# A change to a kernel

A Trainium2 kernel in raw Bass. Each change is traced through the code before it is run; then its result is given, and at the end why.

## The inputs

The reference program's inputs, by name, type and shape:

~~~text
x: float32 [8, 2048, 64]
adj: int32 [2048, 2048]
L0_gnn_W_w: float32 [64, 64]
L0_gnn_W_b: float32 [64]
L0_gnn_a: float32 [128, 2048]
L1_gnn_Wh: float32 [4, 64, 64]
L1_gnn_bh: float32 [4, 64]
L1_gnn_Wo: float32 [64, 256]
L1_gnn_bo: float32 [64]
L1_gnn_gamma: float32 [64]
L1_gnn_beta: float32 [64]
~~~

## The kernel

This version passes the check below. Parts that the changes do not touch are left out, as marked.

~~~python
from contextlib import ExitStack, contextmanager
import concourse.bass as bass
from concourse import mybir
ALU = mybir.AluOpType
ACT = mybir.ActivationFunctionType
AX = mybir.AxisListType
F32 = mybir.dt.float32
F16 = mybir.dt.float16
BF16 = mybir.dt.bfloat16
I32 = mybir.dt.int32
U32 = mybir.dt.uint32
P = 128
B, N, D = 8, 2048, 64
H = 4
NT = N // P
BD = B * D
BANK = 512
SCALE = 32768.0
MASKED_SCORE = 1e16
EPS = 1e-5
LAYER1 = B * H
INSTANCES = LAYER1 + B
OPERAND_DMAS = 6
G = 4
UNITS = B * NT // G
FINISH_STEPS = 42
FLUSH = 5
HALF = NT // 2 * D
def build(nc, x, adj, w0, b0, a, wh, bh, wo, bo, gamma, beta, out):
    ctx = ExitStack()
    with ctx:
        def sb(name, shape, dt):
            return ctx.enter_context(nc.sbuf_tensor(name, shape, dt))
        def dram(name, shape, dt):
            return nc.dram_tensor(name, shape, dt, kind="Internal").ap()
        made = {}
        def sem(name):
            if name not in made:
                made[name] = ctx.enter_context(nc.semaphore(name))
            return made[name]
# ... lines 41 to 46 left out
        ident = sb("ident", [P, P], F32)
        ident16 = sb("ident16", [P, P], BF16)
# ... lines 49 to 58 left out
        q_head = operands[:, 0]
        q_tail = operands[:, 1]
        k_both = operands[:, 2]
        v_parts = sb("v_parts", [P, 2, NT * P], F16)
        scores = sb("scores", [P, 2, N], F32)
        probs = sb("probs", [P, 2, N], F32)
        probsT = sb("probsT", [P, 2, 2, 4, BANK], F16)
        probsT_hi, probsT_lo = probsT[:, 0], probsT[:, 1]
        mask_slot = sb("mask_slot", [P, 2, N], BF16)
        outs = sb("outs", [P, 2, NT * D], F32)
# ... lines 69 to 71 left out
        neg_max = sb("neg_max", [P, 2], F32)
# ... lines 73 to 81 left out
        h32 = mask_slot[:, :, :].rearrange("p u n -> p (u n)").bitcast(F32)
        aT = probsT[:, 1].rearrange("p a k n -> p (a k n)").bitcast(F32).rearrange("p (t f) -> p t f", t=NT)
        a_work = (work, h32.rearrange("p (k n) -> p k n", k=4))
        w_nat = scratch[:, 0:7 * D]
        small = sb("small", [P, 4, NT], F32)
        stats = sb("stats", [P, 3, NT // 2], F32)
        turned = probsT[:, :, :, :, :].rearrange("p a b k n -> p a (b k n)")
        full = turned[:, :, 0:3 * 2 * BANK].bitcast(F32).rearrange("p u (k n) -> p u k n", k=3)
        lead = turned[:, :, 0:3 * 2 * BANK].bitcast(BF16).rearrange("p u (k n w) -> p u k n w", k=3, w=2)[:, :, :, :, 1]
        last_hi = turned[:, :, 3 * 2 * BANK:3 * 2 * BANK + BANK]
        rest = mask_slot[:, :, :].bitcast(F16).rearrange("p u (k n) -> p u k n", k=4)
        ps = ctx.enter_context(nc.psum_tensor("ps", [P, 8, BANK], F32))
        block = ctx.enter_context(nc.Block())
        def pair(ap):
            return ap.rearrange("p (b c) -> p b c", c=D)
        def attention(first, last, eng, step, peeled=2):
            def apart(instance, parity, tiles, fresh):
                for t in tiles:
                    def tile(lag, t=t):
                        if t >= lag:
                            return parity, t - lag
                        return None if fresh else (1 - parity, NT + t - lag)
                    step((instance - LAYER1) * NT + t, t % 2, instance, t, parity, tile)
            def head(instance, parity, fresh=False):
                apart(instance, parity, range(2), fresh)
            def body(instance, parity, fresh=False):
                apart(instance, parity, range(2, peeled), fresh)
                with strided(eng, peeled, NT, 2) as t:
                    for u in range(2):
                        step((instance - LAYER1) * NT + t + u, u, instance, t + u, parity, lambda lag: (parity, t + u - lag))
# ... lines 112 to 121 left out
        def unrolled(eng, step):
            def run(i, p, fresh=False):
                for t in range(NT):
                    def back(lag, t=t):
                        if t >= lag:
                            return i, p, t - lag
                        return None if fresh else (i - 1, 1 - p, NT + t - lag)
                    step(i * NT + t, i, t, p, back)
            run(0, 0, True)
            with eng.Fori(0, LAYER1 // 2 - 1) as r:
                run(r * 2 + 1, 1)
                run(r * 2 + 2, 0)
            run(LAYER1 - 1, 1)
            for t in range(NT, NT + FLUSH):
                step((LAYER1 - 1) * NT + t, LAYER1, t, 0, lambda lag: (LAYER1 - 1, 1, t - lag) if t - lag < NT else None)
        @contextmanager
        def strided(eng, first, end, by):
            with eng.Fori(first // by, end // by) as i:
                yield i * by
        def col(ap, i, w=1):
            return ap[:, i * w:(i + 1) * w] if isinstance(i, int) else ap[:, bass.ts(i, w)]
        def gate(eng, name):
            eng.sem_inc(sem(f"{name}_gate"), 1)
        def since(eng, s, n):
            if not (isinstance(n, int) and n <= 0):
                eng.wait_ge(s, n)
        def stage16(buffer, u, at, n):
            return buffer[:, u, at // 2:(at + n) // 2].bitcast(F16)
        def x_parts(u):
            return stage16(scores, u, 0, G * P).rearrange("p (s k c) -> p s k c", s=G, k=2)
        def xT_parts(u):
            return stage16(scores, u, G * P, G * P)
        def z_in(u):
            return stage16(scores, u, 0, H * G * P)
        def zT_parts(u):
            return stage16(scores, u, H * G * P // 2 * 2, H * G * P)
        def h_parts(u):
            return stage16(probs, u, 0, H * G * P)
        def hT_parts(u):
            return stage16(probs, u, H * G * P, H * G * P)
        def banks16(bank, n):
            return ps[:, bank:bank + n, :].rearrange("p a n -> p (a n)").bitcast(F16)
        def outs_free(eng, instance):
            since(eng, sem("outs_taken"), instance - 1)
        def units(eng, step):
            step(0, 0)
            step(1, 1)
            with strided(eng, 2, UNITS - 2, 2) as k:
                for u in range(2):
                    step(k + u, u)
            step(UNITS - 2, 0)
            step(UNITS - 1, 1)
        def within(k):
            return not isinstance(k, int) or 0 <= k < UNITS
        ones16 = k_both[:, 1, 0:P]
        TURN_BANK = (4, 5, 6, 5)
        BANK_OF = ((4, 5, 6, 4), (6, 5, 4, 6))
        MIDDLE = (5, 4)
        PLACE = ((0, 1, 2), (0, 2, 1))
        def out_slot(tt):
            return ps[:, 7, tt % 8 * D:(tt % 8 + 1) * D]
        def value_sum(u):
            return scores[:, u, N // 2:N]
        def value_parts(u):
            return outs[:, u, :].bitcast(F16)
        def products(u):
            return ps[:, 2 + 2 * u:4 + 2 * u, :].rearrange("p a n -> p (a n)").rearrange("p (s h d) -> p s h d", s=G, h=H)
        def by_tiles(parts, part):
            return parts.rearrange("p (h s k d) -> p s h k d", h=H, s=G, k=2)[:, :, :, part, :]
        def tile_part(u, part):
            return h_parts(u)[:, 0:G * P].rearrange("p (s k d) -> p s k d", s=G, k=2)[:, :, part, :]
        def stores(k, u):
            return (k - u) * 8
        def half_x1(c):
            return col(xs, c, HALF)
        def half_out(b, half):
            return out[b].rearrange("(p t) c -> p (t c)", t=NT)[:, half * HALF:(half + 1) * HALF]
        def finish(eng, c, u, half, name):
            last = name == "last"
            n = 1 if last else c + 1
# ... lines 202 to 205 left out
            def grid(ap):
                return ap.rearrange("p (t c) -> p t c", c=D)
            def over_features(ap):
                return ap.rearrange("p (t o) -> p t o", o=1).to_broadcast([P, NT // 2, D])
            def row(k):
                return rows[:, k:k + 1, :].to_broadcast([P, NT // 2, D])
            steps = []
            def then(instruction):
                steps.append(1)
                instruction.then_inc(sem(f"{name}_step"), 1)
                eng.wait_ge(sem(f"{name}_step"), len(steps) if last else c * FINISH_STEPS + len(steps))
                gate(eng, name)
            def signal(what, instruction, n):
                instruction.then_inc(sem(f"{name}_{what}"), 1)
                eng.wait_ge(sem(f"{name}_{what}"), n)
                gate(eng, name)
            def total(v, k):
                if last:
                    then(eng.tensor_reduce(stats[:, k, :], grid(v), AX.X, ALU.add))
                    return
                w, v, s = D // 2, grid(v), grid(squares)
                while w:
                    o = s[:, :, 0:w] if w > 1 else stats[:, k, :].rearrange("p (t o) -> p t o", o=1)
                    then(eng.tensor_tensor(o, v[:, :, 0:w], v[:, :, w:2 * w], ALU.add))
                    v, w = s, w // 2
# ... lines 231 to 258 left out
        def _(sp):
# ... lines 260 to 271 left out
            def load_adj(t, u):
                sp.dma_start(adj_slot[:, u, :],
                             adj.rearrange("(p t) m -> p (t m)", t=NT)[:, bass.ts(t, N)]).then_inc(sem(f"adj_loaded{u}"), 16)
# ... lines 275 to 300 left out
            def load_part(i, parity, k):
                s = sem(f"operands{parity}")
                if k == 5:
                    sp.dma_start(v_parts[:, parity, :], h_d[:, i, :] if isinstance(i, int) else h_d[:, bass.ds(i, 1), :]).then_inc(s, 16)
                    return
                to, half, part, rows_ = ((q_head, 0, 0, D), (q_tail, 0, 1, D), (k_both, 0, 0, P), (q_head, 1, 0, D), (q_tail, 1, 1, D))[k]
                at = i * P + part * D
                sp.dma_start(to[half * D:half * D + rows_, parity, :],
                             hT_d[at:at + rows_, :] if isinstance(i, int) else hT_d[bass.ds(at, rows_), :]).then_inc(s, 16)
            for i in range(2):
                for k in range(OPERAND_DMAS):
                    load_part(i, i, k)
            def step(g, u, instance, t, parity, tile):
                if t is None:
                    return
                if not (isinstance(g, int) and g == 0):
                    sp.wait_ge(sem("l2_masked1"), g)
                    gate(sp, "sp")
                sp.dma_start(mask_slot[:, 1 - u, :], col(mask, (t + 1) % NT, N)).then_inc(sem(f"mask_staged{1 - u}"), 16)
                k = t - 2 if isinstance(t, int) else OPERAND_DMAS
                if 0 <= k < OPERAND_DMAS and more(instance):
# ... lines 322 to 325 left out
            def more(instance):
                return not isinstance(instance, int) or instance not in (0, LAYER1 - 1, LAYER1, INSTANCES - 1)
            def store_z(i):
                sp.wait_ge(sem("outs_taken"), i + 1)
                gate(sp, "sp")
                sp.dma_start(z_d[:, i, :] if isinstance(i, int) else z_d[:, bass.ds(i, 1), :], z_parts).then_inc(sem("z_stored"), 16)
            def layer1_step(g, i, t, p, back):
                if t == 3 and not isinstance(i, int):
                    sp.wait_ge(sem("weighed"), i * NT)
                    gate(sp, "sp")
                    for k in range(OPERAND_DMAS):
                        load_part(i + 1, 1 - p, k)
                if t == 5 and not (isinstance(i, int) and i == 0):
                    store_z(i - 1)
            unrolled(sp, layer1_step)
            store_z(LAYER1 - 1)
            sp.wait_ge(sem("z_stored"), 16 * LAYER1)
            def load_z(b, j):
                sp.dma_start(z_in(j % 2).rearrange("p (h n) -> p h n", h=H),
                             z_d[:, b * H:(b + 1) * H, j * G * P:(j + 1) * G * P] if isinstance(b, int) else
                             z_d[:, bass.ts(b, H), j * G * P:(j + 1) * G * P]).then_inc(sem(f"z_in{j % 2}"), 16)
# ... lines 347 to 369 left out
            for i in range(2):
                for k in range(OPERAND_DMAS):
                    load_part(LAYER1 + i, i, k)
            sp.dma_start(mask_slot[:, 0, :], mask[:, 0:N]).then_inc(sem("mask_staged0"), 16)
            attention(LAYER1, INSTANCES, sp, step, 2 + OPERAND_DMAS)
            sp.wait_ge(sem("mask_staged0"), 16 * (B * NT // 2 + 1))
# ... lines 376 to 379 left out
        def _(pool):
# ... lines 381 to 390 left out
            pool.tensor_copy(ident16[:, :], ident[:, :]).then_inc(sem("pool_const"), 1)
            pool.tensor_copy(ident_h[:, :], ident[:, :]).then_inc(sem("pool_const"), 1)
            pool.wait_ge(sem("x_loaded"), 16 * B)
            with strided(pool, 0, NT, 2) as t:
# ... lines 395 to 405 left out
            def part_step(k, u):
                since(pool, sem("p1_xT"), k - 1)
                gate(pool, "pool")
                x1 = col(xs, k, G * D).rearrange("p (s c) -> p s c", s=G)
                pool.tensor_copy(x_parts(u)[:, :, 0, :], x1).then_inc(sem("x1_hi"), 1)
                pool.wait_ge(sem("x1_hi"), k + 1)
                gate(pool, "pool")
                pool.tensor_tensor(x_parts(u)[:, :, 1, :], x1, x_parts(u)[:, :, 0, :], ALU.subtract).then_inc(sem("x1_lo"), 1)
            def value_step(k, u):
                pool.wait_ge(sem("p1_value"), k + 1)
                gate(pool, "pool")
                since(pool, sem(f"h_stored{u}"), stores(k, u))
                gate(pool, "pool")
                v = value_sum(u).rearrange("p (s h d) -> p s h d", s=G, h=H)
                pool.tensor_copy(by_tiles(value_parts(u), 0), v).then_inc(sem("p1_value_hi"), 1)
                pool.wait_ge(sem("p1_value_hi"), k + 1)
                gate(pool, "pool")
                pool.tensor_tensor(by_tiles(value_parts(u), 1), v, by_tiles(value_parts(u), 0), ALU.subtract).then_inc(sem("p1_value_lo"), 1)
            def p1_step(k, u):
                part_step(k, u)
                if within(k - 2):
                    value_step(k - 2, u)
            units(pool, p1_step)
            value_step(UNITS - 2, 0)
            value_step(UNITS - 1, 1)
            def remainder(q, place, u, g, source):
                pool.wait_ge(sem(source), g - 1)
                gate(pool, "pool")
                if q == 0:
                    since(pool, sem("weighed"), g - 3)
                    gate(pool, "pool")
                pool.tensor_tensor(rest[:, u, q, :], full[:, u, place, :], lead[:, u, place, :], ALU.subtract).then_inc(sem(f"part_lo{q}"), 1)
            def split_z(i, p, k):
                n = i * 4 + k + 1
                z = outs[:, p, k * 4 * D:(k + 1) * 4 * D].rearrange("p (t d) -> p t d", t=4)
                parts = z_parts.rearrange("p (t k d) -> p t k d", t=NT, k=2)[:, k * 4:(k + 1) * 4]
                inverses = row_inv[:, p, k * 4:(k + 1) * 4].rearrange("p (t o) -> p t o", o=1).to_broadcast([P, 4, D])
                pool.wait_ge(sem("z_leaky"), n)
                gate(pool, "pool")
                pool.wait_ge(sem("inverse"), n)
                gate(pool, "pool")
                pool.tensor_tensor(z, z, inverses, ALU.mult).then_inc(sem("z_scaled"), 1)
                pool.wait_ge(sem("z_scaled"), n)
                gate(pool, "pool")
                if k == 0:
                    since(pool, sem("z_stored"), i * 16)
                    gate(pool, "pool")
                pool.tensor_copy(parts[:, :, 0, :], z).then_inc(sem("z_hi"), 1)
                pool.wait_ge(sem("z_hi"), n)
                gate(pool, "pool")
                pool.tensor_tensor(parts[:, :, 1, :], z, parts[:, :, 0, :], ALU.subtract).then_inc(sem("outs_taken" if k == 3 else "z_lo"), 1)
            def layer1_step(g, i, t, p, back):
                u = t % 2
                if back(2):
                    remainder(0, 0, u, g, "first_copied")
                    remainder(1, PLACE[u][1], u, g, "mid_copied")
                    remainder(2, PLACE[u][2], u, g, "mid_copied")
                if back(5) and back(5)[2] % 4 == 3:
                    split_z(back(5)[0], back(5)[1], back(5)[2] // 4)
            unrolled(pool, layer1_step)
            def half_batch(b, u, half):
                c = 2 * b + half
                pool.wait_ge(sem("l2_out_copied"), b * NT + (half + 1) * (NT // 2))
                pool.wait_ge(sem("l2_inverse"), b * NT + (half + 1) * (NT // 2))
                gate(pool, "pool")
                finish(pool, c, u, half, "f")
                pool.dma_start(half_out(b, half), half_x1(c)).then_inc(sem("out_stored"), 16)
            pool.wait_ge(sem("z_stored"), 16 * LAYER1)
            with strided(pool, 0, B - 2, 2) as b:
# ... lines 475 to 485 left out
        def _(pe):
# ... lines 487 to 525 left out
                    def products(t, hi, lo, start, stop):
                        for j in range(4):
                            m = mask[:, bass.ds(t * N + (sweep + u) * (4 * P) + j * P, P)]
                            pe.matmul(ps[:, 4 * u + j, :], m, hi, start=start, stop=False)
                            last = pe.matmul(ps[:, 4 * u + j, :], m, lo, start=False, stop=stop)
                        return last
# ... lines 532 to 538 left out
            def turn_x1(k, u):
                since(pe, sem("x1_lo"), k + 1)
                since(pe, sem("p1_xT_copied"), k - 1)
                for s in range(G):
                    last = pe.transpose(banks16(u, 1)[:, s * P:(s + 1) * P],
                                        x_parts(u).rearrange("p s k c -> p s (k c)")[:, s, :], ident_h[:, :])
                last.then_inc(sem("p1_xT"), 1)
            def turn_h(k, u):
                pe.wait_ge(sem("p1_lo"), k + 1)
                since(pe, sem("p1_hT_a"), k)
                since(pe, sem("p1_hT_b"), k)
                for c in range(H * G):
                    last = pe.transpose(banks16(6, 2)[:, c * P:(c + 1) * P], h_parts(u)[:, c * P:(c + 1) * P], ident_h[:, :])
                last.then_inc(sem("p1_hT"), 1)
            def p1_step(k, u):
                pe.wait_ge(sem("p1_xT_copied"), k + 1)
                since(pe, sem("p1_lo"), k - 1)
                for s in range(G):
                    o = ps[:, 2 + 2 * u + s // 2, (s % 2) * H * D:(s % 2 + 1) * H * D]
                    for part in range(2):
                        last = pe.matmul(o, xT_parts(u)[:, s * P:(s + 1) * P], w16[:, 0, part, :], start=(part == 0), stop=(part == 1))
                last.then_inc(sem("p1_h"), 1)
                if within(k + 1):
                    turn_x1(k + 1, 1 - u)
                if within(k - 1):
                    turn_h(k - 1, 1 - u)
# ... lines 565 to 569 left out
                def half(c):
                    since(pe, sem(f"l2_masked{c}"), g)
                    for q in range(2):
                        o = ps[:, 2 * c + q, :]
                        w = slice((2 * c + q) * BANK, (2 * c + q + 1) * BANK)
                        k = col(k_both[:, parity], t, P)
                        pe.matmul(o, k, q_head[:, parity, w], start=True, stop=False)
                        last = pe.matmul(o, k, q_tail[:, parity, w], start=False, stop=True)
                    last.then_inc(sem(f"l2_scores{c}"), 1)
                new, old = tile(1), tile(2)
                def turn(q, slot):
                    for j in range(4):
                        c = 4 * q + j
                        last = pe.matmul(ps[:, TURN_BANK[q], j * P:(j + 1) * P], probs[:, slot, c * P:(c + 1) * P], ident[:, :],
                                         start=(j == 0), stop=(j == 3), is_transpose=True, skip_group_check=True)
                    last.then_inc(sem(f"l2_turned{q}"), 1)
                def weigh(q, lag):
                    pe.wait_ge(sem(f"l2_part_lo{q}"), g - lag + 1)
                    slot, held = (u - lag) % 2, tile(lag)[0]
                    for j in range(4):
                        c = 4 * q + j
                        w, v, v_tail = slice(j * P, (j + 1) * P), slice(c * P, c * P + D), slice(c * P + D, (c + 1) * P)
                        hi, lo = probsT_hi[:, slot, q, w], probsT_lo[:, slot, q, w]
                        pe.matmul(ps[:, 7, 0:D], hi, v_parts[:, held, v], start=(c == 0), stop=False)
                        pe.matmul(ps[:, 7, 0:D], hi, v_parts[:, held, v_tail], start=False, stop=False)
                        last = pe.matmul(ps[:, 7, 0:D], lo, v_parts[:, held, v], start=False, stop=(c == NT - 1))
                    return last
# ... lines 597 to 621 left out
            def layer1_step(g, i, t, p, back):
                u = t % 2
                live = t < NT
                turning = back(2)
                if live and t == 0:
                    pe.wait_ge(sem(f"operands{p}"), (i - p) * (8 * OPERAND_DMAS) + 16 * OPERAND_DMAS)
                for c in range(2):
                    if live:
                        since(pe, sem(f"masked{c}"), g)
                        for b in (2 * c, 2 * c + 1):
                            w = slice(b * BANK, (b + 1) * BANK)
                            for rows_ in (q_head, q_tail):
                                scored = pe.matmul(ps[:, b, :], k_both[:, p, t * P:(t + 1) * P], rows_[:, p, w],
                                                   start=(rows_ is q_head), stop=(rows_ is q_tail))
                        scored.then_inc(sem(f"scores{c}"), 1)
                    for b in (2 * c, 2 * c + 1):
                        if not turning:
                            continue
                        if b == 0:
                            pe.wait_ge(sem("exp_done"), g - 1)
                            since(pe, sem("mid_copied"), g - 2)
                        if b == 2:
                            since(pe, sem("part_lo3"), g - 2)
                        if b == 3:
                            pe.wait_ge(sem("first_copied"), g - 1)
                        for j in range(4):
                            key = (4 * b + j) * P
                            flipped = pe.matmul(ps[:, BANK_OF[u][b], j * P:(j + 1) * P], probs[:, u, key:key + P], ident[:, :],
                                                start=(j == 0), stop=(j == 3), is_transpose=True, skip_group_check=True)
                        flipped.then_inc(sem(f"turned{b}"), 1)
                if back(3):
                    old, held, tt = back(3)
                    if tt % 4 == 0:
                        since(pe, sem("out_copied"), old * 4 + tt // 4)
                    for q in range(4):
                        pe.wait_ge(sem(f"part_lo{q}"), g - 2)
                        for j in range(4):
                            w, c = slice(j * P, (j + 1) * P), 4 * q + j
                            v, v_tail = slice(c * P, c * P + D), slice(c * P + D, (c + 1) * P)
                            hi = last_hi[:, 1 - u, w] if q == 3 else lead[:, 1 - u, PLACE[1 - u][q], w]
                            pe.matmul(out_slot(tt), hi, v_parts[:, held, v], start=(c == 0), stop=False)
                            pe.matmul(out_slot(tt), hi, v_parts[:, held, v_tail], start=False, stop=False)
                            added = pe.matmul(out_slot(tt), rest[:, 1 - u, q, w], v_parts[:, held, v], start=False, stop=(c == NT - 1))
                    added.then_inc(sem("weighed"), 1)
            unrolled(pe, layer1_step)
            def turn_z(k, u):
                pe.wait_ge(sem(f"z_in{u}"), (k - u) * 8 + 16)
                since(pe, sem("p2_zT_a"), k - 1)
                since(pe, sem("p2_zT_b"), k - 1)
                for c in range(H * G):
                    last = pe.transpose(banks16(2 * u, 2)[:, c * P:(c + 1) * P], z_in(u)[:, c * P:(c + 1) * P], ident_h[:, :])
                last.then_inc(sem("p2_zT"), 1)
            def turn_h2(k, u):
                pe.wait_ge(sem("p2_lo"), k + 1)
                since(pe, sem("p2_hT"), k - 1)
                for s in range(G):
                    last = pe.transpose(banks16(6 + u, 1)[:, s * P:(s + 1) * P], h_parts(u)[:, s * P:(s + 1) * P], ident_h[:, :])
                last.then_inc(sem("p2_turned"), 1)
# ... lines 680 to 699 left out
        def _(act):
            act.wait_ge(sem("a_turned"), 4)
            for q in range(4):
                act.copy(aT[:, 4 * q:4 * q + 4, :], ps[:, 2 + q, :].rearrange("p (j n) -> p j n", j=4)).then_inc(sem("a_copied"), 1)
            with strided(act, 0, NT, 2) as t:
                for u in range(2):
# ... lines 706 to 717 left out
            def copy_xT(k, u):
                act.wait_ge(sem("p1_xT"), k + 1)
                since(act, sem("p1_h"), k - 1)
                act.copy(xT_parts(u), banks16(u, 1)[:, 0:G * P]).then_inc(sem("p1_xT_copied"), 1)
            def copy_hT(k, u):
                act.wait_ge(sem("p1_hT"), k + 1)
                since(act, sem(f"hT_stored{u}"), stores(k, u))
                act.copy(hT_parts(u)[:, 0:2 * G * P], banks16(6, 1)).then_inc(sem("p1_hT_a"), 1)
            def p1_step(k, u):
                act.wait_ge(sem("p1_h"), k + 1)
                since(act, sem("p1_hT"), k - 1)
                since(act, sem(f"h_stored{u}"), stores(k, u))
                act.copy(by_tiles(h_parts(u), 0), products(u)).then_inc(sem("p1_hi"), 1)
                if within(k + 1):
                    copy_xT(k + 1, 1 - u)
                if within(k - 1):
                    copy_hT(k - 1, 1 - u)
# ... lines 735 to 737 left out
            def step(g, u, instance, t, parity, tile):
                if isinstance(t, int) and t == 2:
                    outs_free(act, instance)
                if tile(1):
# ... lines 742 to 744 left out
                    act.activation(probs[:, 1 - u, :], scores[:, 1 - u, :], ACT.Exp, bias=neg_max[:, 1 - u:2 - u], scale=-1.0,
                                   accum_out=col(row_sum[:, old], tt)).then_inc(sem("l2_exp_done"), 1)
                def head(q, slot, n):
                    act.wait_ge(sem(f"l2_turned{q}"), n)
                    act.activation(probsT_hi[:, slot, q, :], ps[:, TURN_BANK[q], :], ACT.Copy, scale=SCALE).then_inc(sem(f"l2_part_hi{q}"), 1)
                if tile(2):
                    head(3, u, g - 1)
                if tile(1):
                    head(0, 1 - u, g)
                if tile(3):
                    old, tt = tile(3)
                    act.wait_ge(sem("l2_weighed"), g - 2)
                    act.activation(col(outs[:, old], tt, D), ps[:, 7, 0:D], ACT.Copy, scale=1.0 / SCALE).then_inc(sem("l2_out_copied"), 1)
                if tile(1):
                    head(1, 1 - u, g)
                    head(2, 1 - u, g)
            def layer1_step(g, i, t, p, back):
                u = t % 2
                if back(1):
                    old, held, tt = back(1)
                    act.wait_ge(sem("masked1"), g)
                    since(act, sem("turned3"), g - 2)
                    act.activation(probs[:, 1 - u, :], scores[:, 1 - u, :], ACT.Exp, bias=neg_max[:, 1 - u:2 - u], scale=-1.0,
                                   accum_out=row_sum[:, held, tt:tt + 1]).then_inc(sem("exp_done"), 1)
                if back(4) and back(4)[2] % 4 == 3:
                    old, held, tt = back(4)
                    k = tt // 4
                    act.wait_ge(sem("weighed"), g - 3)
                    act.activation(outs[:, held, k * 4 * D:(k + 1) * 4 * D], ps[:, 7, k % 2 * 4 * D:(k % 2 + 1) * 4 * D], ACT.Copy,
                                   scale=1.0 / SCALE).then_inc(sem("out_copied"), 1)
                if back(2):
                    since(act, sem("weighed"), g - 3)
                    act.wait_ge(sem("turned2"), g - 1)
                    act.activation(full[:, u, 1:3, :], ps[:, MIDDLE[u]:MIDDLE[u] + 2, :], ACT.Copy, scale=SCALE).then_inc(sem("mid_copied"), 1)
                    act.wait_ge(sem("turned3"), g - 1)
                    act.activation(last_hi[:, u, :], ps[:, BANK_OF[u][3], :], ACT.Copy, scale=SCALE).then_inc(sem("part_hi3"), 1)
            unrolled(act, layer1_step)
            def copy_zT(k, u):
                act.wait_ge(sem("p2_zT"), k + 1)
                since(act, sem("p2_h"), k - 1)
                act.copy(zT_parts(u)[:, 0:2 * G * P], banks16(2 * u, 1)).then_inc(sem("p2_zT_a"), 1)
            def p2_step(k, u):
                act.wait_ge(sem("p2_h"), k + 1)
                since(act, sem("p2_turned"), k - 1)
                since(act, sem(f"h2_stored{u}"), stores(k, u))
                act.copy(tile_part(u, 0), ps[:, 4 + u, 0:G * D].rearrange("p (s d) -> p s d", s=G)).then_inc(sem("p2_hi"), 1)
                if within(k + 1):
                    copy_zT(k + 1, 1 - u)
                if within(k - 1):
                    copy_h2T(k - 1, 1 - u)
            def copy_h2T(k, u):
                act.wait_ge(sem("p2_turned"), k + 1)
                since(act, sem(f"h2T_stored{u}"), stores(k, u))
                act.copy(hT_parts(u)[:, 0:G * P], banks16(6 + u, 1)[:, 0:G * P]).then_inc(sem("p2_hT"), 1)
            copy_zT(0, 0)
            units(act, p2_step)
# ... lines 801 to 803 left out
        def _(dve):
# ... lines 805 to 839 left out
            def over(ap):
                return ap.rearrange("p (b o) -> p b o", o=1).to_broadcast([P, B, D])
# ... lines 842 to 890 left out
            def copy_hT(k, u):
                dve.wait_ge(sem("p1_hT"), k + 1)
                since(dve, sem(f"hT_stored{u}"), stores(k, u))
                dve.tensor_copy(hT_parts(u)[:, 2 * G * P:4 * G * P], banks16(7, 1)).then_inc(sem("p1_hT_b"), 1)
            def p1_step(k, u):
                dve.wait_ge(sem("p1_hi"), k + 1)
                since(dve, sem("p1_value_lo"), k - 1)
                dve.tensor_tensor(value_sum(u).rearrange("p (s h d) -> p s h d", s=G, h=H), products(u),
                                  bh_rows[:, :, :].rearrange("p (o h) d -> p o h d", o=1).to_broadcast([P, G, H, D]),
                                  ALU.add).then_inc(sem("p1_value"), 1)
                dve.tensor_tensor(by_tiles(h_parts(u), 1), products(u), by_tiles(h_parts(u), 0), ALU.subtract).then_inc(sem("p1_lo"), 1)
                if within(k - 1):
                    copy_hT(k - 1, 1 - u)
            units(dve, p1_step)
            copy_hT(UNITS - 1, 1)
            def step(g, u, instance, t, parity, tile):
                def masked(c):
                    dve.wait_ge(sem(f"l2_scores{c}"), g + 1)
                    if c == 1:
# ... lines 910 to 916 left out
                    dve.tensor_tensor_reduce(scores[:, u, w], ps[:, 2 * c:2 * c + 2, :].rearrange("p a n -> p (a n)"), mask_slot[:, u, w],
                                             -1.0, start, ALU.add, ALU.min,
                                             (neg_max0 if c == 0 else neg_max)[:, u:u + 1]).then_inc(sem(f"l2_masked{c}"), 1)
                def remainder(q, slot, n):
                    dve.wait_ge(sem(f"l2_part_hi{q}"), n)
                    dve.scalar_tensor_tensor(probsT_lo[:, slot, q, :], ps[:, TURN_BANK[q], :], SCALE, probsT_hi[:, slot, q, :],
                                             ALU.mult, ALU.subtract).then_inc(sem(f"l2_part_lo{q}"), 1)
                if t is not None:
                    masked(0)
# ... lines 926 to 934 left out
                if tile(1):
                    new, tt = tile(1)
                    dve.wait_ge(sem("l2_exp_done"), g)
                    dve.reciprocal(col(row_inv[:, new], tt), col(row_sum[:, new], tt)).then_inc(sem("l2_inverse"), 1)
            def layer1_step(g, i, t, p, back):
                u = t % 2
                if back(2):
                    dve.wait_ge(sem("turned0"), g - 1)
                    since(dve, sem("weighed"), g - 3)
                    dve.tensor_scalar(full[:, u, 0, :], ps[:, BANK_OF[u][0], :], SCALE, None, ALU.mult).then_inc(sem("first_copied"), 1)
                for c in range(2):
                    if t < NT:
                        dve.wait_ge(sem(f"scores{c}"), g + 1)
                        if c == 0:
                            since(dve, sem("exp_done"), g - 1)
                        else:
                            dve.wait_ge(sem("masked0"), g + 1)
                        gate(dve, "dve")
                        w = slice(c * 2 * BANK, (c + 1) * 2 * BANK)
                        start = 3.0e38 if c == 0 else neg_max0[:, u:u + 1]
                        dve.tensor_tensor_reduce(scores[:, u, w], ps[:, 2 * c:2 * c + 2, :].rearrange("p a n -> p (a n)"),
                                                 mask[:, t * N + c * 2 * BANK:t * N + (c + 1) * 2 * BANK], -1.0, start, ALU.add, ALU.min,
                                                 (neg_max0 if c == 0 else neg_max)[:, u:u + 1]).then_inc(sem(f"masked{c}"), 1)
                if back(5) and back(5)[2] % 4 == 3:
                    old, held, tt = back(5)
                    k = tt // 4
                    dve.wait_ge(sem("out_copied"), old * 4 + k + 1)
                    four = outs[:, held, k * 4 * D:(k + 1) * 4 * D]
                    dve.scalar_tensor_tensor(four, four, 0.2, four, ALU.mult, ALU.max).then_inc(sem("z_leaky"), 1)
                if back(2):
                    dve.wait_ge(sem("part_hi3"), g - 1)
                    dve.scalar_tensor_tensor(rest[:, u, 3, :], ps[:, BANK_OF[u][3], :], SCALE, last_hi[:, u, :],
                                             ALU.mult, ALU.subtract).then_inc(sem("part_lo3"), 1)
                    old, held, tt = back(2)
                    if tt % 4 == 3:
                        dve.wait_ge(sem("exp_done"), g - 1)
                        dve.reciprocal(row_inv[:, held, tt - 3:tt + 1], row_sum[:, held, tt - 3:tt + 1]).then_inc(sem("inverse"), 1)
            dve.wait_ge(sem("mask_ready"), NT)
            unrolled(dve, layer1_step)
            def copy_zT(k, u):
                dve.wait_ge(sem("p2_zT"), k + 1)
                since(dve, sem("p2_h"), k - 1)
                dve.tensor_copy(zT_parts(u)[:, 2 * G * P:4 * G * P], banks16(2 * u + 1, 1)).then_inc(sem("p2_zT_b"), 1)
            def p2_step(k, u):
                dve.wait_ge(sem("p2_hi"), k + 1)
                dve.tensor_tensor(tile_part(u, 1), ps[:, 4 + u, 0:G * D].rearrange("p (s d) -> p s d", s=G), tile_part(u, 0),
                                  ALU.subtract).then_inc(sem("p2_lo"), 1)
                if within(k + 1):
                    copy_zT(k + 1, 1 - u)
# ... lines 984 to 990 left out
_INS = ['x', 'adj', 'L0_gnn_W_w', 'L0_gnn_W_b', 'L0_gnn_a', 'L1_gnn_Wh', 'L1_gnn_bh', 'L1_gnn_Wo', 'L1_gnn_bo',
        'L1_gnn_gamma', 'L1_gnn_beta']
def kernel(**inputs):
# ... lines 994 to 999 left out
    for name in _INS:
        v = _np.ascontiguousarray(inputs[name])
        arrays[f"in_{name}"] = v
        args.append(nc.dram_tensor(f"in_{name}", v.shape, _mybir.dt.from_np(v.dtype), kind="ExternalInput").ap())
    args.append(nc.dram_tensor("out_0", (B, N, D), F32, kind="ExternalOutput").ap())
# ... lines 1005 to 1008 left out
~~~

## The check

Each version is built for the chip and then run in the instruction-level simulator with its race detector on. The run must end, and the outputs must be finite and agree with the reference within bounds. A version can fail by a data race, a semaphore race, a deadlock, NaN or inf, wrong values, a read of memory that it has not written, or a refusal by the build. The simulator fills memory that was never written with NaN and refuses most reads of bytes that still belong to an earlier tile. The race detector takes semaphore waits and drains, with what follows from them, as order. Queue order serves between TensorE's matmuls and transposes, except in the row-tile case below; on another engine it does not order a compute instruction's write after an earlier compute instruction's read, whatever the distance. It also counts as data races, when nothing orders them, two engines on one PSUM bank and 32-partition quadrant, reads included; two matmuls from different row tiles of one tiling mode into one bank and quadrant; and two Pool instructions in which different Q7 cores both read or both write the same 16 partitions, the cores being counted from each operand's start partition. A wait on an engine's compute instruction covers its earlier compute instructions. Most reads of SBUF or PSUM bytes last written under another tensor's name are refused, padding included.

## Change 1, to the kernel above

~~~diff
--- before.py
+++ after.py
@@ -25,6 +25,8 @@
 UNITS = B * NT // G
 FINISH_STEPS = 42
 FLUSH = 5
+LOG_SCALE = 10.397207708399179
+OWN = 3 * BANK
 HALF = NT // 2 * D
 def build(nc, x, adj, w0, b0, a, wh, bh, wo, bo, gamma, beta, out):
     ctx = ExitStack()
@@ -85,11 +87,11 @@
         w_nat = scratch[:, 0:7 * D]
         small = sb("small", [P, 4, NT], F32)
         stats = sb("stats", [P, 3, NT // 2], F32)
-        turned = probsT[:, :, :, :, :].rearrange("p a b k n -> p a (b k n)")
-        full = turned[:, :, 0:3 * 2 * BANK].bitcast(F32).rearrange("p u (k n) -> p u k n", k=3)
-        lead = turned[:, :, 0:3 * 2 * BANK].bitcast(BF16).rearrange("p u (k n w) -> p u k n w", k=3, w=2)[:, :, :, :, 1]
-        last_hi = turned[:, :, 3 * 2 * BANK:3 * 2 * BANK + BANK]
-        rest = mask_slot[:, :, :].bitcast(F16).rearrange("p u (k n) -> p u k n", k=4)
+        high = probs[:, :, :].rearrange("p u n -> p (u n)").bitcast(BF16).rearrange("p (u n w) -> p u n w", u=2, w=2)[:, :, :, 1]
+        highT = probsT[:, 0].rearrange("p u k n -> p u (k n)").bitcast(BF16)
+        lowT = probsT[:, 1].rearrange("p u k n -> p u (k n)")
+        low = mask_slot[:, :, :].bitcast(F16)
+        shifted_max = sb("shifted_max", [P, 2], F32)
         ps = ctx.enter_context(nc.psum_tensor("ps", [P, 8, BANK], F32))
         block = ctx.enter_context(nc.Block())
         def pair(ap):
@@ -175,11 +177,10 @@
             return not isinstance(k, int) or 0 <= k < UNITS
         ones16 = k_both[:, 1, 0:P]
         TURN_BANK = (4, 5, 6, 5)
-        BANK_OF = ((4, 5, 6, 4), (6, 5, 4, 6))
-        MIDDLE = (5, 4)
-        PLACE = ((0, 1, 2), (0, 2, 1))
+        def high_bank(half):
+            return ps[:, 4 + half, :].bitcast(BF16)
         def out_slot(tt):
-            return ps[:, 7, tt % 8 * D:(tt % 8 + 1) * D]
+            return ps[:, 6 + tt // 4 % 2, tt % 4 * D:(tt % 4 + 1) * D]
         def value_sum(u):
             return scores[:, u, N // 2:N]
         def value_parts(u):
@@ -337,6 +338,14 @@
                         load_part(i + 1, 1 - p, k)
                 if t == 5 and not (isinstance(i, int) and i == 0):
                     store_z(i - 1)
+                if back(2):
+                    sp.wait_ge(sem("low_head"), g - 1)
+                    gate(sp, "sp")
+                    sp.wait_ge(sem("low_rest"), g - 1)
+                    gate(sp, "sp")
+                    since(sp, sem("weighed"), g - 3)
+                    gate(sp, "sp")
+                    sp.dma_start_transpose(lowT[:, t % 2, :].rearrange("p (c q) -> p c q", q=P), low[:, t % 2, :]).then_inc(sem("low_turned"), 16)
             unrolled(sp, layer1_step)
             store_z(LAYER1 - 1)
             sp.wait_ge(sem("z_stored"), 16 * LAYER1)
@@ -428,13 +437,6 @@
             units(pool, p1_step)
             value_step(UNITS - 2, 0)
             value_step(UNITS - 1, 1)
-            def remainder(q, place, u, g, source):
-                pool.wait_ge(sem(source), g - 1)
-                gate(pool, "pool")
-                if q == 0:
-                    since(pool, sem("weighed"), g - 3)
-                    gate(pool, "pool")
-                pool.tensor_tensor(rest[:, u, q, :], full[:, u, place, :], lead[:, u, place, :], ALU.subtract).then_inc(sem(f"part_lo{q}"), 1)
             def split_z(i, p, k):
                 n = i * 4 + k + 1
                 z = outs[:, p, k * 4 * D:(k + 1) * 4 * D].rearrange("p (t d) -> p t d", t=4)
@@ -455,11 +457,13 @@
                 gate(pool, "pool")
                 pool.tensor_tensor(parts[:, :, 1, :], z, parts[:, :, 0, :], ALU.subtract).then_inc(sem("outs_taken" if k == 3 else "z_lo"), 1)
             def layer1_step(g, i, t, p, back):
-                u = t % 2
-                if back(2):
-                    remainder(0, 0, u, g, "first_copied")
-                    remainder(1, PLACE[u][1], u, g, "mid_copied")
-                    remainder(2, PLACE[u][2], u, g, "mid_copied")
+                u = 1 - t % 2
+                if back(1):
+                    pool.wait_ge(sem("exp_done"), g)
+                    gate(pool, "pool")
+                    since(pool, sem("low_turned"), (g - 2) * 16)
+                    gate(pool, "pool")
+                    pool.tensor_tensor(low[:, u, N - OWN:N], probs[:, u, N - OWN:N], high[:, u, N - OWN:N], ALU.subtract).then_inc(sem("low_rest"), 1)
                 if back(5) and back(5)[2] % 4 == 3:
                     split_z(back(5)[0], back(5)[1], back(5)[2] // 4)
             unrolled(pool, layer1_step)
@@ -625,44 +629,40 @@
                 turning = back(2)
                 if live and t == 0:
                     pe.wait_ge(sem(f"operands{p}"), (i - p) * (8 * OPERAND_DMAS) + 16 * OPERAND_DMAS)
-                for c in range(2):
+                if back(4):
+                    old, held, tt = back(4)
+                    pe.wait_ge(sem("low_turned"), (g - 3) * 16)
+                    for c in range(NT):
+                        added = pe.matmul(out_slot(tt), lowT[:, u, c * P:(c + 1) * P], v_parts[:, held, c * P:c * P + D],
+                                          start=False, stop=(c == NT - 1))
+                    added.then_inc(sem("weighed"), 1)
+                for half in range(2):
                     if live:
-                        since(pe, sem(f"masked{c}"), g)
-                        for b in (2 * c, 2 * c + 1):
+                        since(pe, sem(f"masked{half}"), g)
+                        for b in (2 * half, 2 * half + 1):
                             w = slice(b * BANK, (b + 1) * BANK)
-                            for rows_ in (q_head, q_tail):
-                                scored = pe.matmul(ps[:, b, :], k_both[:, p, t * P:(t + 1) * P], rows_[:, p, w],
-                                                   start=(rows_ is q_head), stop=(rows_ is q_tail))
-                        scored.then_inc(sem(f"scores{c}"), 1)
-                    for b in (2 * c, 2 * c + 1):
-                        if not turning:
-                            continue
-                        if b == 0:
+                            pe.matmul(ps[:, b, :], k_both[:, p, t * P:(t + 1) * P], q_head[:, p, w], start=True, stop=False)
+                            scored = pe.matmul(ps[:, b, :], k_both[:, p, t * P:(t + 1) * P], q_tail[:, p, w], start=False, stop=True)
+                        scored.then_inc(sem(f"scores{half}"), 1)
+                    if turning:
+                        if half == 0:
                             pe.wait_ge(sem("exp_done"), g - 1)
-                            since(pe, sem("mid_copied"), g - 2)
-                        if b == 2:
-                            since(pe, sem("part_lo3"), g - 2)
-                        if b == 3:
-                            pe.wait_ge(sem("first_copied"), g - 1)
-                        for j in range(4):
-                            key = (4 * b + j) * P
-                            flipped = pe.matmul(ps[:, BANK_OF[u][b], j * P:(j + 1) * P], probs[:, u, key:key + P], ident[:, :],
-                                                start=(j == 0), stop=(j == 3), is_transpose=True, skip_group_check=True)
-                        flipped.then_inc(sem(f"turned{b}"), 1)
+                        since(pe, sem(f"high_copied{half}"), g - 2)
+                        for j in range(8):
+                            key = (8 * half + j) * P
+                            flipped = pe.transpose(high_bank(half)[:, j * P:(j + 1) * P], high[:, u, key:key + P], ident16[:, :])
+                        flipped.then_inc(sem(f"turned{half}"), 1)
                 if back(3):
                     old, held, tt = back(3)
                     if tt % 4 == 0:
-                        since(pe, sem("out_copied"), old * 4 + tt // 4)
-                    for q in range(4):
-                        pe.wait_ge(sem(f"part_lo{q}"), g - 2)
-                        for j in range(4):
-                            w, c = slice(j * P, (j + 1) * P), 4 * q + j
-                            v, v_tail = slice(c * P, c * P + D), slice(c * P + D, (c + 1) * P)
-                            hi = last_hi[:, 1 - u, w] if q == 3 else lead[:, 1 - u, PLACE[1 - u][q], w]
-                            pe.matmul(out_slot(tt), hi, v_parts[:, held, v], start=(c == 0), stop=False)
-                            pe.matmul(out_slot(tt), hi, v_parts[:, held, v_tail], start=False, stop=False)
-                            added = pe.matmul(out_slot(tt), rest[:, 1 - u, q, w], v_parts[:, held, v], start=False, stop=(c == NT - 1))
-                    added.then_inc(sem("weighed"), 1)
+                        since(pe, sem("out_copied"), old * 4 + tt // 4 - 1)
+                    for c in range(NT):
+                        if c % 8 == 0:
+                            pe.wait_ge(sem(f"high_copied{c // 8}"), g - 2)
+                        w = highT[:, 1 - u, c * P:(c + 1) * P]
+                        pe.matmul(out_slot(tt), w, v_parts[:, held, c * P:c * P + D], start=(c == 0), stop=False)
+                        added = pe.matmul(out_slot(tt), w, v_parts[:, held, c * P + D:(c + 1) * P], start=False, stop=False)
+                    added.then_inc(sem("high_weighed"), 1)
             unrolled(pe, layer1_step)
             def turn_z(k, u):
                 pe.wait_ge(sem(f"z_in{u}"), (k - u) * 8 + 16)
@@ -762,22 +762,21 @@
                 u = t % 2
                 if back(1):
                     old, held, tt = back(1)
-                    act.wait_ge(sem("masked1"), g)
-                    since(act, sem("turned3"), g - 2)
-                    act.activation(probs[:, 1 - u, :], scores[:, 1 - u, :], ACT.Exp, bias=neg_max[:, 1 - u:2 - u], scale=-1.0,
+                    act.wait_ge(sem("max_shifted"), g)
+                    since(act, sem("turned1"), g - 2)
+                    since(act, sem("low_rest"), g - 2)
+                    since(act, sem("low_head"), g - 2)
+                    act.activation(probs[:, 1 - u, :], scores[:, 1 - u, :], ACT.Exp, bias=shifted_max[:, 1 - u:2 - u], scale=-1.0,
                                    accum_out=row_sum[:, held, tt:tt + 1]).then_inc(sem("exp_done"), 1)
                 if back(4) and back(4)[2] % 4 == 3:
                     old, held, tt = back(4)
                     k = tt // 4
                     act.wait_ge(sem("weighed"), g - 3)
-                    act.activation(outs[:, held, k * 4 * D:(k + 1) * 4 * D], ps[:, 7, k % 2 * 4 * D:(k % 2 + 1) * 4 * D], ACT.Copy,
-                                   scale=1.0 / SCALE).then_inc(sem("out_copied"), 1)
+                    act.copy(outs[:, held, k * 4 * D:(k + 1) * 4 * D], ps[:, 6 + k % 2, 0:4 * D]).then_inc(sem("out_copied"), 1)
                 if back(2):
-                    since(act, sem("weighed"), g - 3)
-                    act.wait_ge(sem("turned2"), g - 1)
-                    act.activation(full[:, u, 1:3, :], ps[:, MIDDLE[u]:MIDDLE[u] + 2, :], ACT.Copy, scale=SCALE).then_inc(sem("mid_copied"), 1)
-                    act.wait_ge(sem("turned3"), g - 1)
-                    act.activation(last_hi[:, u, :], ps[:, BANK_OF[u][3], :], ACT.Copy, scale=SCALE).then_inc(sem("part_hi3"), 1)
+                    since(act, sem("high_weighed"), g - 3)
+                    act.wait_ge(sem("turned1"), g - 1)
+                    act.copy(highT[:, u, N // 2:N], high_bank(1)).then_inc(sem("high_copied1"), 1)
             unrolled(act, layer1_step)
             def copy_zT(k, u):
                 act.wait_ge(sem("p2_zT"), k + 1)
@@ -940,8 +939,8 @@
                 u = t % 2
                 if back(2):
                     dve.wait_ge(sem("turned0"), g - 1)
-                    since(dve, sem("weighed"), g - 3)
-                    dve.tensor_scalar(full[:, u, 0, :], ps[:, BANK_OF[u][0], :], SCALE, None, ALU.mult).then_inc(sem("first_copied"), 1)
+                    since(dve, sem("high_weighed"), g - 3)
+                    dve.tensor_copy(highT[:, u, 0:N // 2], high_bank(0)).then_inc(sem("high_copied0"), 1)
                 for c in range(2):
                     if t < NT:
                         dve.wait_ge(sem(f"scores{c}"), g + 1)
@@ -961,13 +960,17 @@
                     dve.wait_ge(sem("out_copied"), old * 4 + k + 1)
                     four = outs[:, held, k * 4 * D:(k + 1) * 4 * D]
                     dve.scalar_tensor_tensor(four, four, 0.2, four, ALU.mult, ALU.max).then_inc(sem("z_leaky"), 1)
+                if t < NT:
+                    dve.wait_ge(sem("masked1"), g + 1)
+                    dve.tensor_scalar(shifted_max[:, u:u + 1], neg_max[:, u:u + 1], LOG_SCALE, None, ALU.add).then_inc(sem("max_shifted"), 1)
+                if back(1):
+                    dve.wait_ge(sem("exp_done"), g)
+                    since(dve, sem("low_turned"), (g - 2) * 16)
+                    dve.tensor_tensor(low[:, 1 - u, 0:N - OWN], probs[:, 1 - u, 0:N - OWN], high[:, 1 - u, 0:N - OWN],
+                                      ALU.subtract).then_inc(sem("low_head"), 1)
                 if back(2):
-                    dve.wait_ge(sem("part_hi3"), g - 1)
-                    dve.scalar_tensor_tensor(rest[:, u, 3, :], ps[:, BANK_OF[u][3], :], SCALE, last_hi[:, u, :],
-                                             ALU.mult, ALU.subtract).then_inc(sem("part_lo3"), 1)
                     old, held, tt = back(2)
                     if tt % 4 == 3:
-                        dve.wait_ge(sem("exp_done"), g - 1)
                         dve.reciprocal(row_inv[:, held, tt - 3:tt + 1], row_sum[:, held, tt - 3:tt + 1]).then_inc(sem("inverse"), 1)
             dve.wait_ge(sem("mask_ready"), NT)
             unrolled(dve, layer1_step)
~~~

### Trace

1. The diff, hunk by hunk.
 - Constants: adds `LOG_SCALE` and `OWN` = 1536.
 - Views: `full`, `lead`, `last_hi` and `rest` go. `high` is the upper bf16 halves of `probs`, `highT` is `probsT[:, 0]`, `lowT` is `probsT[:, 1]`, `low` is `mask_slot` as F16. `shifted_max` is new.
 - Banks: `high_bank(half)` is bank 4 or 5. `out_slot` moves to banks 6 and 7, four tiles each.
 - SP: a DMA transpose of `low` into `lowT` per tile, on the semaphore `low_turned`.
 - Pool: `remainder` goes; one subtract writes `low` columns 512 to 2047 (`low_rest`).
 - PE: low products at lag 4 (`weighed`), bf16 transposes at lag 2, high products at lag 3 (`high_weighed`).
 - ACT: Exp takes `shifted_max`; the out copy loses its scale; a copy of bank 5 (`high_copied1`).
 - DVE: a copy of bank 4, an add for `shifted_max`, a subtract for `low` columns 0 to 511, and a reciprocal without its own wait.

2. Scale. `LOG_SCALE` is ln 32768, so Exp gives probabilities times 32768. `accum_out` sums the same scaled values, and `split_z` multiplies by their inverse, so the factor cancels and the plain `act.copy` is right. The remainder is below about 2^-7 of 32768, or 256, which fits F16. The value survives.

3. `shifted_max`. At DVE step g the add follows `dve.wait_ge(sem("masked1"), g + 1)`. Does it overwrite a value Exp still needs? Slot u was read by Exp of tile g-2, and DVE waited `exp_done` >= g-1 in the same step, before its c == 0 reduction. That also orders the new `neg_max` write behind the older add, because that Exp waited `max_shifted`. Both hazards are closed.

4. Exp overwriting `probs`. At ACT step g it writes slot 1-u, last holding tile g-3. Its readers are PE transposes, Pool and DVE. The waits `turned1`, `low_rest` and `low_head` >= g-2 each cover tile g-3, and `turned0` precedes `turned1` on PE. Closed.

5. Banks 4 and 5. A bank holds 1024 bf16, and eight transposes of 128 fill it exactly; in and out are both bf16, with the bf16 `ident16`. PE at step g waits `high_copied{half}` >= g-2, which is the copy of tile g-3, the preceding user. DVE touches only bank 4 and ACT only bank 5 here, each after its `turned` wait. No collision appears.

6. Accumulation. The high group for tile g-3 starts at step g with `start=(c == 0)` and ends with `stop=False`; the low group for that tile comes at the beginning of step g+1 with `start=False`. Could another start clear the bits between? The Trainium skill's PSUM page says a first matmul clears the whole bank in the quadrants written. Between the two groups PE issues only work into banks 0 to 5, and the next tile's high start follows the low group. With tile 0: high at step 3, low at the head of step 4, then tile 1's start. Bits set for tile 0 are still set. Tile 0's data stays when tile 1 clears bits. Good.

7. Banks 6 and 7 against the ACT read. At g = 7 ACT reads bank 6 after `weighed` >= 4, which PE reaches after the low group of tile 3. PE then writes tile 4 into bank 7. Tile 8 returns to bank 6 at step 11 and waits `out_copied` >= 0*4 + 2 - 1 = 1. For instance 1, tt = 0, group 4, the wait is 3: groups 0 to 2 copied, bank 6's last group being 2. Correct.

8. `highT`: DVE and ACT write slot u at step g for tile g-2; the earlier reader is the high group of tile g-4, and `high_weighed` >= g-3 covers it. PE reads after `high_copied` >= g-2, tile g-3. Matches.

9. Reciprocal without its wait: DVE waits `exp_done` >= g in `back(1)`, or at t = NT+1 had waited for that count one step earlier. Tile g-2 is covered.

10. Progress. SP at t = 3 of instance i waits `weighed` >= i*NT; PE reaches it at the head of its step i*NT+3, needing the transpose issued at SP step i*NT+1. `store_z` at t = 5 needs Pool step i*NT+4, whose inputs rest on earlier SP steps. At g, DVE's `low_head` needs Exp of tile g-1, which needs `max_shifted` g from step g-1. No cycle was found.

11. The DMA transpose. `lowT` block c receives `low` columns c*128 to c*128+127 turned, the layout PE uses as stationary. It is 2-byte, SBUF to SBUF, issued from SP, the only transposing stream in the printed code. The printed code does not show how the builder takes the three-dimensional output; nothing printed contradicts it.

12. The semaphore `low_turned`. Each transpose does `.then_inc(sem("low_turned"), 16)`, one name for both slots. Let T(n) be the transpose of tile n, issued at SP step n+2. Can T(n+1) be in flight before T(n) has landed?
 Take T(2), issued at step 4, and T(3), at step 5. Before T(3), SP waits `low_head` >= 4, `low_rest` >= 4 and `weighed` >= 2.
 - `low_head` 4 is DVE step 4, which waited `low_turned` >= (4-2)*16 = 32: T(0) and T(1).
 - `low_rest` 4 is Pool step 4, with the same 32.
 - `weighed` 2 is the low group of tile 1 at PE step 5, which waited (5-3)*16 = 32.
 None of these waits for 48, so T(2) may still run when T(3) is issued.

13. Who waits on a count in between? PE at step 6, for tile 2, has `pe.wait_ge(sem("low_turned"), (g - 3) * 16)` = 48. DVE and Pool at step 5 also wait 48, before overwriting `low` slot 0, which T(2) reads. With 32 landed, 48 can be met by T(2)'s sixteen increments, by T(3)'s, or by a mixture.
 Does the common queue order them? The Trainium skill's DMA page says completion is not FIFO per issuing engine, and warns that two DMAs in flight on one semaphore can satisfy a wait before the first has landed. So it does not.

14. Could another edge close it? ACT's Exp waits for `max_shifted`, `turned1`, `low_rest` and `low_head`; none of these chains waits 48 before T(3) is issued. The other SP gates concern `weighed` at t = 3 and `outs_taken` at t = 5. At g = 5 in instance 0 neither runs, since both are excluded for i = 0. The code's other streamed buffers use a name per slot (`mask_staged{u}`, `z_in{u}`, `h_stored{u}`); this one does not. The overlap stands, from T(0) and T(1) onward: SP step 3 waits `low_head` and `low_rest` >= 2 (DVE and Pool step 2, `since` 0) and `weighed` 0, so T(1) goes out without T(0).

15. Weighing. Accumulation, banks and ordering of the high path all close. The single `low_turned` shared by two transposes in flight is met at the very first pair: PE, Pool and DVE waits for 16 can be met by T(1) instead of T(0). The unordered reads of `lowT` that follow are a consequence. A builder refusal of the transpose form is possible but unsupported by anything printed. The forecast is a semaphore race.

Verdict before the run: it fails with a semaphore race (chance of passing: 13 in 100).

### Result

The version failed with a semaphore race.

~~~text
SemaphoreRace: Pool (I-1462) waits for semaphore $122 low_turned >= 16, which can be met by SP (I-195) (incremented it to 16) and also by SP (I-201) (incremented it to 32): on hardware the wait may pass after either.
~~~

## Trying a fix

Steps 12 to 15 found it. Pool (I-1462), waiting `low_turned` >= 16, is Pool step 3; SP (I-195) and SP (I-201) are T(0) and T(1). This repair gives each slot its own count, in the DMA and in all three consumers, PE, Pool and DVE.

~~~diff
--- before.py
+++ after.py
@@ -346,5 +346,5 @@
                     since(sp, sem("weighed"), g - 3)
                     gate(sp, "sp")
-                    sp.dma_start_transpose(lowT[:, t % 2, :].rearrange("p (c q) -> p c q", q=P), low[:, t % 2, :]).then_inc(sem("low_turned"), 16)
+                    sp.dma_start_transpose(lowT[:, t % 2, :].rearrange("p (c q) -> p c q", q=P), low[:, t % 2, :]).then_inc(sem(f"low_turned{t % 2}"), 16)
             unrolled(sp, layer1_step)
             store_z(LAYER1 - 1)
@@ -462,5 +462,5 @@
                     pool.wait_ge(sem("exp_done"), g)
                     gate(pool, "pool")
-                    since(pool, sem("low_turned"), (g - 2) * 16)
+                    since(pool, sem(f"low_turned{u}"), (g - 1 - u) * 8)
                     gate(pool, "pool")
                     pool.tensor_tensor(low[:, u, N - OWN:N], probs[:, u, N - OWN:N], high[:, u, N - OWN:N], ALU.subtract).then_inc(sem("low_rest"), 1)
@@ -632,5 +632,5 @@
                 if back(4):
                     old, held, tt = back(4)
-                    pe.wait_ge(sem("low_turned"), (g - 3) * 16)
+                    pe.wait_ge(sem(f"low_turned{u}"), (g - 2 - u) * 8)
                     for c in range(NT):
                         added = pe.matmul(out_slot(tt), lowT[:, u, c * P:(c + 1) * P], v_parts[:, held, c * P:c * P + D],
@@ -966,5 +966,5 @@
                 if back(1):
                     dve.wait_ge(sem("exp_done"), g)
-                    since(dve, sem("low_turned"), (g - 2) * 16)
+                    since(dve, sem(f"low_turned{1 - u}"), (g - 2 + u) * 8)
                     dve.tensor_tensor(low[:, 1 - u, 0:N - OWN], probs[:, 1 - u, 0:N - OWN], high[:, 1 - u, 0:N - OWN],
                                       ALU.subtract).then_inc(sem("low_head"), 1)
~~~

T(n) leaves its slot's count at 8*(n - n%2) + 16. Pool and DVE at step n+3 and PE at step n+4 now wait for exactly that. T(n+2) goes out only after `low_head` and `low_rest` reach n+3, so T(n) has landed and cannot be confused with it. The new risk is an error in the parity arithmetic; it gives 16 at Pool and DVE step 3 and at PE steps 4 and 5. A hidden fault in the transpose layout or at a phase change weighs more. Chance of passing: 82 in 100.

The patched version passed the check.

The run confirms that the slot counts remove the race and that no second fault stops this version in the check; the patched version was not run on a chip. The patch cures the fault: T(n) and T(n+1) may still be in flight together, on different semaphores. It gives up no overlap and no part of the change, and adds only one semaphore name. The four edits were tested together, so none is proven alone.

## Why change 1 failed

The deciding rule for DMA increments such as these is that a wait must be met by the increments it counts: a DMA's increment that it does not count has to be ordered after the wait or after the counted ones. The check's message applies it, and the Trainium skill's DMA page agrees that two DMAs in flight on one semaphore can satisfy a wait early. Before the change these lines had no DMA: Pool and DVE made the remainders, on one `part_lo{q}` per part.

On a chip, Pool or DVE could overwrite `low`, or PE read `lowT`, before the earlier transpose finished (not run).

The trace in hindsight. Steps 12 to 14 decided it, and they hold. Step 6 is loose: the low group heads the next PE step, so PE issues no work at all between the two groups, into banks 0 to 5 or elsewhere. Step 9 names a wrong count for t = NT+1: one step earlier DVE had waited `exp_done` >= g-1, not g, where g is the number of the step at t = NT+1. Tile g-2 needs only g-1, so the closure holds. The doubt in step 11 over the form of the transpose is settled for the build and the simulator by the patched version's pass, which keeps the same operands. The pass also bears out the closures of steps 2 to 10 under this check.

To carry over. When a per-tile DMA alternates between two slots, check whether the next DMA is ordered after the previous one's completion, or after every wait that leaves the next one's increments out of its count. If it is ordered after neither, such a wait on a semaphore shared by both slots does not say which transfer has landed.
